# Attention loop and expert blocks: separate semaphores for the query split, an earlier start of scores, and reordered ScalarE and VectorE steps

A Trainium2 kernel in raw Bass, reviewed for correctness before it was run.

## The reference

~~~python
import numpy as np
import jax
import jax.numpy as jnp
def _softmax(x, axis=-1):
    return jax.nn.softmax(x, axis=axis)
def _gelu(x):
    return jax.nn.gelu(x, approximate=True)
def _silu(x):
    return jax.nn.silu(x)
def _sigmoid(x):
    return jax.nn.sigmoid(x)
def _layernorm(x, axis=-1, eps=1e-05):
    m = jnp.mean(x, axis=axis, keepdims=True)
    v = jnp.var(x, axis=axis, keepdims=True)
    return (x - m) / jnp.sqrt(v + eps)
def _scatter_add(tgt, idx, src, axis=0):
    return tgt.at[idx].add(src)
def _segment_sum(src, seg, n):
    return jax.ops.segment_sum(src, seg, n)
kernel_name = 'mk_flamingo_gated_d1_seqx_r4_d37100'
def setup_inputs(seed: int=0):
    np.random.seed(seed)
    _w = jnp.asarray
    def _rec_inputs():
        import jax
        import jax.numpy as jnp
        _rk = jax.random.key(seed)
        x = 7.22e-05 + 1 * jax.random.normal(jax.random.fold_in(_rk, 1), (2, 1024, 256), jnp.float32)
        _lenS = 1024 - jax.random.randint(jax.random.fold_in(_rk, 7), (2,), 0, max(1, 1024 // 4) + 1, jnp.int32)
        _lenS2 = 154 - jax.random.randint(jax.random.fold_in(_rk, 8), (2,), 0, max(1, 154 // 4) + 1, jnp.int32)
        _ctx_1024P = jax.random.normal(jax.random.fold_in(_rk, 11), (2, 16, 256), jnp.float32)
        _ctx_1024c = jax.random.dirichlet(jax.random.fold_in(_rk, 511), 0.3 * jnp.ones((16,), jnp.float32), (2, 154))
        _ctx_1024t = jnp.einsum('bsk,bkd->bsd', _ctx_1024c, _ctx_1024P)
        _ctx_1024t = _ctx_1024t * jax.lax.rsqrt(jnp.mean(jnp.square(_ctx_1024t)) + 1e-12) * 0.953939
        ctx_1024 = 4.13588e-05 + 0.999923 * (_ctx_1024t + 0.3 * jax.random.normal(jax.random.fold_in(_rk, 611), (2, 154, 256), jnp.float32))
        _validS = jnp.arange(1024)[None, :] < _lenS[:, None]
        _validS2 = jnp.arange(154)[None, :] < _lenS2[:, None]
        _causal = jnp.tril(jnp.ones((1024, 1024), dtype=bool))
        mask_BxSxS2_ik1 = jnp.where(jnp.broadcast_to(_validS2[:, None, :], (2, 1024, 154)), 1, 0).astype(jnp.int32)
        _g = jax.random.normal(jax.random.fold_in(_rk, 9001), (2, 1), jnp.float32)
        _g = jnp.sign(_g) * jnp.maximum(jnp.abs(_g), 1.0) + (_g == 0) * 1.0
        g_xattn = _g[0]
        g_ffn = _g[1]
        return (x, ctx_1024, mask_BxSxS2_ik1, g_xattn, g_ffn)
    x, ctx_1024, mask_BxSxS2_ik1, g_xattn, g_ffn = _rec_inputs()
    def _L0_xattn_setup():
        import jax, jax.numpy as jnp
        import numpy as np
        DIM = 256
        NUM_HEADS = 16
        key = jax.random.key(seed)
        ks = jax.random.split(key, 10)
        b, t, s, d = (4, 512, 512, DIM)
        scale = 1.0 / np.sqrt(d)
        return {'q': jax.random.normal(ks[0], (b, t, d), jnp.float32), 'k': jax.random.normal(ks[1], (b, s, d), jnp.float32), 'v': jax.random.normal(ks[2], (b, s, d), jnp.float32), 'attention_mask': jax.random.randint(ks[3], (b, t, s), 0, 2, jnp.int32), 'Wq': jax.random.normal(ks[4], (d, d), jnp.float32) * scale, 'bq': jnp.zeros((d,), jnp.float32), 'Wk': jax.random.normal(ks[5], (d, d), jnp.float32) * scale, 'bk': jnp.zeros((d,), jnp.float32), 'Wv': jax.random.normal(ks[6], (d, d), jnp.float32) * scale, 'bv': jnp.zeros((d,), jnp.float32)}
    _L0_xattn_all = _L0_xattn_setup()
    _L0_xattn_in = {k: v for k, v in _L0_xattn_all.items() if k in ('Wq', 'bq', 'Wk', 'bk', 'Wv', 'bv')}
    del _L0_xattn_all
    def _L0_ffn_setup():
        import jax, jax.numpy as jnp
        import numpy as np
        import math
        N_EMBD = 256
        HIDDEN = 4 * N_EMBD
        N_EXPERTS = 8
        TOP_K = 2
        B, T = (4, 512)
        def new_gelu(x):
            c = math.sqrt(2.0 / math.pi)
            return 0.5 * x * (1.0 + jnp.tanh(c * (x + 0.044715 * x * x * x)))
        def _moe_forward(x, Wfc_s, bfc_s, Wproj_s, bproj_s, Wr, Wfc, bfc, Wproj, bproj):
            Bb, Tt, C = x.shape
            xf = x.reshape(Bb * Tt, C)
            N = Bb * Tt
            shared = new_gelu(xf @ Wfc_s + bfc_s) @ Wproj_s + bproj_s
            logits = xf @ Wr
            probs = jax.nn.softmax(logits, axis=-1)
            topk_p, topk_i = jax.lax.top_k(probs, TOP_K)
            topk_p = topk_p / jnp.sum(topk_p, axis=-1, keepdims=True)
            gate = jnp.zeros((N, N_EXPERTS), dtype=xf.dtype)
            gate = gate.at[jnp.arange(N)[:, None], topk_i].add(topk_p)
            routed = jnp.zeros_like(xf)
            for e in range(N_EXPERTS):
                h = new_gelu(xf @ Wfc[e] + bfc[e]) @ Wproj[e] + bproj[e]
                routed = routed + h * gate[:, e:e + 1]
            return (shared + routed).reshape(Bb, Tt, C)
        key = jax.random.key(seed)
        ks = jax.random.split(key, 10)
        s = 0.02
        return {'x': jax.random.normal(ks[0], (B, T, N_EMBD), dtype=jnp.float32), 'Wfc_s': jax.random.normal(ks[1], (N_EMBD, HIDDEN), dtype=jnp.float32) * s, 'bfc_s': jnp.zeros((HIDDEN,), dtype=jnp.float32), 'Wproj_s': jax.random.normal(ks[2], (HIDDEN, N_EMBD), dtype=jnp.float32) * s, 'bproj_s': jnp.zeros((N_EMBD,), dtype=jnp.float32), 'Wr': jax.random.normal(ks[3], (N_EMBD, N_EXPERTS), dtype=jnp.float32) * s, 'Wfc': jax.random.normal(ks[4], (N_EXPERTS, N_EMBD, HIDDEN), dtype=jnp.float32) * s, 'bfc': jnp.zeros((N_EXPERTS, HIDDEN), dtype=jnp.float32), 'Wproj': jax.random.normal(ks[5], (N_EXPERTS, HIDDEN, N_EMBD), dtype=jnp.float32) * s, 'bproj': jnp.zeros((N_EXPERTS, N_EMBD), dtype=jnp.float32)}
    _L0_ffn_all = _L0_ffn_setup()
    _L0_ffn_in = {k: v for k, v in _L0_ffn_all.items() if k in ('Wfc_s', 'bfc_s', 'Wproj_s', 'bproj_s', 'Wr', 'Wfc', 'bfc', 'Wproj', 'bproj')}
    del _L0_ffn_all
    return {'x': x, 'ctx_1024': ctx_1024, 'mask_BxSxS2_ik1': mask_BxSxS2_ik1, 'g_xattn': g_xattn, 'g_ffn': g_ffn, 'L0_xattn_Wq': _L0_xattn_in['Wq'], 'L0_xattn_bq': _L0_xattn_in['bq'], 'L0_xattn_Wk': _L0_xattn_in['Wk'], 'L0_xattn_bk': _L0_xattn_in['bk'], 'L0_xattn_Wv': _L0_xattn_in['Wv'], 'L0_xattn_bv': _L0_xattn_in['bv'], 'L0_ffn_Wfc_s': _L0_ffn_in['Wfc_s'], 'L0_ffn_bfc_s': _L0_ffn_in['bfc_s'], 'L0_ffn_Wproj_s': _L0_ffn_in['Wproj_s'], 'L0_ffn_bproj_s': _L0_ffn_in['bproj_s'], 'L0_ffn_Wr': _L0_ffn_in['Wr'], 'L0_ffn_Wfc': _L0_ffn_in['Wfc'], 'L0_ffn_bfc': _L0_ffn_in['bfc'], 'L0_ffn_Wproj': _L0_ffn_in['Wproj'], 'L0_ffn_bproj': _L0_ffn_in['bproj']}
def reference(x, ctx_1024, mask_BxSxS2_ik1, g_xattn, g_ffn, L0_xattn_Wq, L0_xattn_bq, L0_xattn_Wk, L0_xattn_bk, L0_xattn_Wv, L0_xattn_bv, L0_ffn_Wfc_s, L0_ffn_bfc_s, L0_ffn_Wproj_s, L0_ffn_bproj_s, L0_ffn_Wr, L0_ffn_Wfc, L0_ffn_bfc, L0_ffn_Wproj, L0_ffn_bproj):
    import jax
    import jax.numpy as jnp
    def _L0_xattn_ref(q, k, v, attention_mask, Wq, bq, Wk, bk, Wv, bv):
        import jax, jax.numpy as jnp
        import numpy as np
        DIM = 256
        NUM_HEADS = 16
        b, t_q, d = q.shape
        _, t_kv, _ = k.shape
        h = NUM_HEADS
        qp = (q @ Wq.T + bq).reshape(b, t_q, h, d // h).transpose(0, 2, 1, 3)
        kp = (k @ Wk.T + bk).reshape(b, t_kv, h, d // h).transpose(0, 2, 1, 3)
        vp = (v @ Wv.T + bv).reshape(b, t_kv, h, d // h).transpose(0, 2, 1, 3)
        scores = jnp.einsum('bhqd,bhkd->bhqk', qp, kp) / jnp.sqrt(jnp.float32(d))
        mask = (attention_mask == 1)[:, None, :, :]
        scores = jnp.where(mask, -jnp.inf, scores)
        attn = jax.nn.softmax(scores, axis=-1)
        out = jnp.einsum('bhqk,bhkd->bhqd', attn, vp)
        return out.transpose(0, 2, 1, 3).reshape(b, t_q, d)
    def _L0_ffn_ref(x, Wfc_s, bfc_s, Wproj_s, bproj_s, Wr, Wfc, bfc, Wproj, bproj):
        import jax, jax.numpy as jnp
        import numpy as np
        import math
        N_EMBD = 256
        HIDDEN = 4 * N_EMBD
        N_EXPERTS = 8
        TOP_K = 2
        B, T = (4, 512)
        def new_gelu(x):
            c = math.sqrt(2.0 / math.pi)
            return 0.5 * x * (1.0 + jnp.tanh(c * (x + 0.044715 * x * x * x)))
        def _moe_forward(x, Wfc_s, bfc_s, Wproj_s, bproj_s, Wr, Wfc, bfc, Wproj, bproj):
            Bb, Tt, C = x.shape
            xf = x.reshape(Bb * Tt, C)
            N = Bb * Tt
            shared = new_gelu(xf @ Wfc_s + bfc_s) @ Wproj_s + bproj_s
            logits = xf @ Wr
            probs = jax.nn.softmax(logits, axis=-1)
            topk_p, topk_i = jax.lax.top_k(probs, TOP_K)
            topk_p = topk_p / jnp.sum(topk_p, axis=-1, keepdims=True)
            gate = jnp.zeros((N, N_EXPERTS), dtype=xf.dtype)
            gate = gate.at[jnp.arange(N)[:, None], topk_i].add(topk_p)
            routed = jnp.zeros_like(xf)
            for e in range(N_EXPERTS):
                h = new_gelu(xf @ Wfc[e] + bfc[e]) @ Wproj[e] + bproj[e]
                routed = routed + h * gate[:, e:e + 1]
            return (shared + routed).reshape(Bb, Tt, C)
        return _moe_forward(x, Wfc_s, bfc_s, Wproj_s, bproj_s, Wr, Wfc, bfc, Wproj, bproj)
    x = x + jnp.tanh(g_xattn[0]) * _L0_xattn_ref(_layernorm(x, axis=-1), ctx_1024, ctx_1024, mask_BxSxS2_ik1, L0_xattn_Wq, L0_xattn_bq, L0_xattn_Wk, L0_xattn_bk, L0_xattn_Wv, L0_xattn_bv)
    x = x + jnp.tanh(g_ffn[0]) * _L0_ffn_ref(_layernorm(x, axis=-1), L0_ffn_Wfc_s, L0_ffn_bfc_s, L0_ffn_Wproj_s, L0_ffn_bproj_s, L0_ffn_Wr, L0_ffn_Wfc, L0_ffn_bfc, L0_ffn_Wproj, L0_ffn_bproj)
    return x
_drawn_inputs = setup_inputs
def setup_inputs(seed=0):
    import zlib
    import numpy as np
    out = dict(_drawn_inputs(seed))
    spreads = {'L0_xattn_bq': (0.0, 0.8),
     'L0_xattn_bk': (0.0, 0.8),
     'L0_xattn_bv': (0.0, 0.1),
     'L0_ffn_bfc_s': (0.0, 0.1),
     'L0_ffn_bproj_s': (0.0, 0.1),
     'L0_ffn_bfc': (0.0, 0.372),
     'L0_ffn_bproj': (0.0, 0.1)}
    factors = {}
    for name, (base, spread) in spreads.items():
        noise = np.random.default_rng([zlib.crc32(name.encode()), seed]).standard_normal(out[name].shape)
        drawn = base * np.exp(spread * noise) if base else spread * noise
        out[name] = jnp.asarray(drawn.astype(out[name].dtype))
    for name, factor in factors.items():
        out[name] = (out[name] * factor).astype(out[name].dtype)
    return out
~~~

## The kernel before

This version passed the check below.

Parts that the change does not touch are left out, as marked.

~~~python
from contextlib import ExitStack
import concourse.bass as bass
from concourse import mybir
FP32 = mybir.dt.float32
FP32R = mybir.dt.float32r
INT32 = mybir.dt.int32
ALU = mybir.AluOpType
ACT = mybir.ActivationFunctionType
AX = mybir.AxisListType
P = 128
B, T, D = 2, 1024, 256
KV = 154
H, HD = 16, 16
NE = 8
TILES = B * T // P
GT = 2
GROUPS = TILES // GT
GN = GT * P
KC = D // P
HALVES = H * HD // P
HH = H // HALVES
HW = HH * KV
HEADS = [(0, 3), (3, 3), (6, 2)]
NCH = -(-HW // P)
CHROWS = [min(P, HW - P * c) for c in range(NCH)]
CHUNKS = [(0, 4), (4, 4), (8, 2)]
STEPS = HALVES * GT
NB = len(HEADS)
UNITS = STEPS * NB
BG = T // GN
LATE_T = 4
LATE_LO = 5
PV_FIRST = {0: (4, 7), 2: (7, 10)}
PV_SECOND = {6: (0, 4), 7: (4, 7), 8: (7, 10)}
FC_UNITS = (2, 3, 4, 5)
KVR = KV - P
MASKED = 1e30
HID = 4 * D
HC = HID // P
PAIRS = HC // 2
TOPK = 2
BT = 2
BN = BT * P
SHARED = TILES // BT
FIRST = 4
BLOCKS = TILES * TOPK // BT + NE - 1
ROWS = BLOCKS * BN
NBLOCKS = SHARED + BLOCKS
LOADS = BLOCKS + 2
PIECES = 4
PT = TILES // PIECES
OUT_PARTS = [(0, PT), (PT, 2 * PT), (2 * PT, 3 * PT), (3 * PT, TILES - BT), (TILES - BT, TILES)]
EPS = 1e-5
SQ = -1.0 / 16.0
def build(nc, x, ctx_kv, mask, g_xattn, g_ffn, wq, bq, wk, bk, wv, bv,
          wfc_s, bfc_s, wproj_s, bproj_s, wr, wfc, bfc, wproj, bproj, out):
    ctx = ExitStack()
    with ctx:
        def sb(name, shape, dt=FP32):
            return ctx.enter_context(nc.sbuf_tensor(name, shape, dt))
        def ps(name):
            return ctx.enter_context(nc.psum_tensor(name, [P, 512], FP32))
        def sem(name):
            return ctx.enter_context(nc.semaphore(name))
        x_rows = nc.dram_tensor("x_rows", [TILES * P, D], FP32, kind="Internal").ap()
        x_sorted = nc.dram_tensor("x_sorted", [ROWS, D], FP32, kind="Internal").ap()
        z_rows = nc.dram_tensor("z_rows", [ROWS, D], FP32, kind="Internal").ap()
        vx = [nc.dram_tensor(f"v_blocks_{n}", [B, HALVES, NCH * P, P], FP32, kind="Internal").ap() for n in ("hi", "lo")]
        X = sb("X", [P, TILES, D])
# ... lines 70 to 109 left out
        def att_sb(name, shape, dt=FP32):
            return attention.enter_context(nc.sbuf_tensor(name, shape, dt))
        kb = att_sb("kb", [P, B, 2, HALVES, HW], FP32R)
        mask_big = att_sb("mask_big", [P, TILES, KV], FP32R)
        vs = [att_sb(f"vs_{n}", [P, HALVES, NCH, P], FP32R) for n in ("hi", "lo")]
        q_hi = att_sb("q_hi", [P, HALVES, GN], FP32R)
        q_lo = att_sb("q_lo", [P, HALVES, GN], FP32R)
# ... lines 117 to 122 left out
        def tmp(name, shape, dt=FP32):
            return early.enter_context(nc.sbuf_tensor(name, shape, dt))
# ... lines 125 to 140 left out
        y2 = att_sb("y2", [P, GT, D])
        y2t_hi = att_sb("y2t_hi", [P, KC, GN], FP32R)
        y2t_lo = att_sb("y2t_lo", [P, KC, GN], FP32R)
        ot = att_sb("ot", [P, HALVES, GN])
        rden = att_sb("rden", [P, GT, HALVES, HH])
# ... lines 146 to 208 left out
        v_ready = sem("v_ready")
        mask_ready = sem("mask_ready")
        kb_ready = [sem("kb_ready_0"), sem("kb_ready_1")]
        tanh_ready = sem("tanh_ready")
        veps_ready = sem("veps_ready")
        rstd_ready = sem("rstd_ready")
        y1_ready = sem("y1_ready")
        y2_ready = sem("y2_ready")
        s_full = sem("s_full")
        s_max = sem("s_max")
        s_free = sem("s_free")
        t_full = sem("t_full")
        t_hi = sem("t_hi")
        t_free = sem("t_free")
        pv_done = sem("pv_done")
        m_full = sem("m_full")
        m_hi = sem("m_hi")
        m_free = sem("m_free")
        ot_done = sem("ot_done")
        dv = sem("dv")
        x_zero = sem("x_zero")
        rows_stored = sem("rows_stored")
        ld_b1 = sem("ld_b1")
        ld_b2 = sem("ld_b2")
        counts_in = sem("counts_in")
        counts_full = sem("counts_full")
        b1_full = sem("b1_full")
        gap_ready = sem("gap_ready")
        e_gap_ready = sem("e_gap_ready")
        blocks_ready = sem("blocks_ready")
        pos_ready = sem("pos_ready")
        scattered = sem("scattered")
        gathered = [sem(f"gathered_{j}") for j in range(PIECES)]
        fc_in = [sem("fc_in_0"), sem("fc_in_1")]
        pj_in = [sem("pj_in_0"), sem("pj_in_1")]
# ... lines 244 to 250 left out
        xt_ready = sem("xt_ready")
        biases_set = sem("biases_set")
        h_full = sem("h_full")
        h_act = sem("h_act")
        h_ready = sem("h_ready")
        y_full = sem("y_full")
        y_evac = sem("y_evac")
        z_out = [sem("z_out_0"), sem("z_out_1")]
        combined = sem("combined")
        out_done = sem("out_done")
        block = ctx.enter_context(nc.Block())
        pv_bank, misc_bank = m_bank
        x_bank, y_bank = t_bank[0], (pv_bank, t_bank[1])
        M_ALL = 5 * GROUPS
        def m_base(g, before):
            return (2, 4, g * 5 - 3)[before]
        def hi_base(g, before):
            return (2, 4, g * 3)[before]
        def unit(v):
            n, i = divmod(v % UNITS, NB)
            return (n, i) + divmod(n, GT)
        def rows(c0, m):
            if CHROWS[c0 + m - 1] == CHROWS[c0]:
                return [(CHROWS[c0], c0, c0 + m)]
            return [(CHROWS[c0], c0, c0 + m - 1), (CHROWS[c0 + m - 1], c0 + m - 1, c0 + m)]
        H0 = PAIRS
        def biases_of(n):
            return 2 if n < FIRST else min(n - FIRST + 3, BLOCKS + 4)
        @block.sync
        def _(sp):
            with nc.allow_non_contiguous_dma(reason="small columns"):
                for i, w in enumerate((wq, wk, wv)):
                    sp.dma_start(w3[:, i], w.rearrange("(o p) i -> p o i", p=P)).then_inc(ld_w, 16)
                sp.dma_start(ctx_a[:, :, :], ctx_kv[:, 0:P, :].rearrange("b p d -> p b d")).then_inc(ld_c, 16)
                sp.dma_start(ctx_b[:, :, :], ctx_kv[:, P:KV, :].rearrange("b p d -> p b d")).then_inc(ld_c, 16)
# ... lines 286 to 340 left out
                def expert(t):
                    return sp.value_load(block_e[0:1, bass.ds(t, 1)], min_val=0, max_val=NE - 1)
                shared_fc = wfc_s.rearrange("(a k) n -> a k n", a=1)
                shared_pj = wproj_s.rearrange("(a k) n -> a k n", a=1)
# ... lines 345 to 373 left out
                def body(t, par, store=True, weights=None):
                    sp.wait_ge(xt_full, t + FIRST + 1)
                    load_x(x_sorted, (t + 1) * BN)
                    pj, fc = weights() if weights else (shared_pj, shared_fc)
                    sp.wait_ge(pj_ready, (t + 2) * PAIRS)
                    load_pj(1 - par, pj)
                    if store:
                        store_z(t - 1, 1 - par)
                    sp.wait_ge(fc_ready, (t + 2) * PAIRS)
                    load_fc(1 - par, fc)
                def routed(t):
                    def weights():
                        e = expert(t)
                        return wproj[bass.ds(e, 1)], wfc[bass.ds(e, 1)]
                    return weights
                body(0, 0, False, routed(2))
                with sp.Fori(0, (BLOCKS - 3) // 2) as i:
# ... lines 391 to 404 left out
        def _(pool):
# ... lines 406 to 409 left out
            pool.sem_inc(s_free, 4)
            pool.sem_inc(t_full, UNITS - NB + 1)
            pool.sem_inc(t_free, 2)
            pool.sem_inc(pv_done, 2)
            pool.sem_inc(m_free, 1)
            pool.sem_inc(ot_done, 1)
            pool.sem_inc(rows_stored, 16)
# ... lines 417 to 423 left out
            nc.gpsimd.affine_select(out=ident[:, :], in_=ident[:, :], compare_op=ALU.not_equal, fill=1.0,
                                    base=0, pattern=[[-1, P]], channel_multiplier=1).then_inc(consts, 1)
            nc.gpsimd.affine_select(out=head_rows[:, :], in_=head_rows[:, :], compare_op=ALU.is_ge, fill=0.0,
                                    base=0, pattern=[[-HD, HH]], channel_multiplier=1).then_inc(c_pool, 1)
            pool.wait_ge(c_pool, 4)
            nc.gpsimd.affine_select(out=head_rows[:, :], in_=head_rows[:, :], compare_op=ALU.is_ge, fill=0.0,
                                    base=HD - 1, pattern=[[HD, HH]], channel_multiplier=-1).then_inc(consts, 1)
            nc.gpsimd.memset(e_const[:, :], 2.718281828459045).then_inc(c_pool, 1)
            nc.gpsimd.memset(ones[:, :], 1.0).then_inc(c_pool, 1)
            nc.gpsimd.memset(before_p[:, :], 1.0).then_inc(c_pool, 1)
            nc.gpsimd.memset(before_e[:, :, :], 1.0).then_inc(c_pool, 1)
            nc.gpsimd.iota(iota_e[:, :], pattern=[[1, NE]], base=0, channel_multiplier=0, allow_small_or_imprecise_dtypes=True).then_inc(c_pool, 1)
            nc.gpsimd.iota(iota_b[:, :], pattern=[[1, BLOCKS]], base=0, channel_multiplier=0, allow_small_or_imprecise_dtypes=True).then_inc(c_pool, 1)
            pool.wait_ge(c_pool, 10)
            nc.gpsimd.affine_select(out=before_p[:, :], in_=before_p[:, :], compare_op=ALU.is_gt, fill=0.0,
                                    base=0, pattern=[[1, P]], channel_multiplier=-1).then_inc(c_pool, 1)
            nc.gpsimd.affine_select(out=before_e[:, :, :], in_=before_e[:, :, :], compare_op=ALU.is_gt, fill=0.0,
                                    base=0, pattern=[[1, NE], [-1, NE]], channel_multiplier=0).then_inc(c_pool, 1)
            with pool.Fori(0, 2 * GROUPS) as n:
                pool.wait_ge(veps_ready, n + 1)
# ... lines 444 to 484 left out
        def _(pe):
# ... lines 486 to 508 left out
            def y_turned(use, y):
                pe.wait_ge(m_free, use + 1)
                for k in range(KC):
                    for j in range(GT):
                        last = nc.tensor.transpose(misc_bank[:, (k * GT + j) * P:(k * GT + j + 1) * P], y[:, j, k * P:(k + 1) * P], ident[:, :])
                last.then_inc(m_full, 1)
            def q_product(use):
                pe.wait_ge(m_free, use + 1)
                for hf in range(HALVES):
                    for k in range(KC):
# ... lines 519 to 534 left out
            def scores(g, b, u):
                n, i, hf, j = unit(u)
                h0, nh = HEADS[i]
                ql, qh = (q[:, hf, j * P:(j + 1) * P] for q in (q_lo, q_hi))
                pe.wait_ge(s_free, g * UNITS + u + 1)
                out = s_bank[u % 4][:, 0:nh * KV]
                cols = slice(h0 * KV, (h0 + nh) * KV)
# ... lines 542 to 548 left out
            def turn(g, v):
                n, i, hf, j = unit(v)
                c0, m = CHUNKS[i]
                pe.wait_ge(s_free, g * UNITS + v + (2 if i < NB - 1 else 1) + 4)
                pe.wait_ge(t_free, g * UNITS + v + 1)
                for c in range(c0, c0 + m):
                    r = CHROWS[c]
# ... lines 556 to 569 left out
            def out_turned(g, use):
                pe.wait_ge(ot_done, g + 1)
                pe.wait_ge(m_free, use + 1)
                for hf in range(HALVES):
                    for j in range(GT):
                        last = nc.tensor.transpose(misc_bank[:, j * D + hf * P:j * D + (hf + 1) * P], ot[:, hf, j * P:(j + 1) * P], ident[:, :])
                last.then_inc(m_full, 1)
            def router_logits(use):
                pe.wait_ge(m_free, use + 1)
                for j in range(GT):
                    for k in range(KC):
                        for i, y in enumerate((y2t_hi, y2t_lo)):
                            last = mm(misc_bank[:, j * 2 * NE:(j + 1) * 2 * NE], y[:, k, j * P:(j + 1) * P],
                                      wr_parts[:, k].rearrange("p a e -> p (a e)"), start=k == 0 and i == 0, stop=k == KC - 1 and i == 1)
                last.then_inc(m_full, 1)
            def body(g, b, b_before, before, more):
                base = m_base(g, before)
                pe.wait_ge(m_free, base + 1)
                for u in range(UNITS):
                    scores(g, b, u)
                    if u == 1 and before == 2:
                        pe.wait_ge(y2_ready, g - 1)
                        y_turned(base, y2)
                    if u == 3 and before == 2:
                        router_logits(base + 1)
                        base += 2
                    if u in PV_FIRST and before:
                        pv(0, *PV_FIRST[u])
                    if u in PV_SECOND and before:
                        if PV_SECOND[u][0] == 0:
                            pv_inputs(b_before, 1, g * UNITS)
                        pv(1, *PV_SECOND[u])
                    if u == 6 and more:
                        pe.wait_ge(y1_ready, g + 2)
                        y_turned(base, y1)
                        base += 1
                    if u == 10 and before:
                        out_turned(g, base)
                        base += 1
                    if u == 11 and more:
                        q_product(base)
                    if u == LATE_T and not before:
                        pe.wait_ge(v_added, 2)
                    if u >= LATE_T or before:
                        turn(g, u - LATE_T)
                pe.wait_ge(ot_done, g + 1)
                pv_inputs(b, 0, g * UNITS + UNITS // 2)
                pv(0, 0, PV_FIRST[0][0])
            pe.wait_ge(kb_ready[0], 2 * HALVES)
# ... lines 619 to 668 left out
            router_logits(M_ALL - 4)
            pv_inputs(B - 1, 1, GROUPS * UNITS)
            turn_x(0)
            pv(1, 0, NCH)
# ... lines 673 to 693 left out
            block_of(FIRST + BLOCKS - 1, BLOCKS, 1)
            with pe.Fori(FIRST + BLOCKS, NBLOCKS - 1) as n:
                block_of(n, LOADS - 1, 0)
            block_of(NBLOCKS - 1, LOADS - 1, 0, False)
        @block.scalar
        def _(act):
            A = nc.scalar.activation
            act.wait_ge(ld_small, 16 * 6)
            A(tg_x[:, :], gate_x[:, :], ACT.Tanh).then_inc(tanh_ready, 1)
            A(tg_f[:, :], gate_f[:, :], ACT.Tanh).then_inc(tanh_ready, 1)
            def hi_of(out, use):
                act.wait_ge(m_full, use + 1)
                A(out, misc_bank[:, :], ACT.Copy).then_inc(m_hi, 1)
            def q_hi_of(use):
                act.wait_ge(m_full, use + 1)
                for hf in range(HALVES):
                    last = A(q_hi[:, hf, :], misc_bank[:, hf * GN:(hf + 1) * GN], ACT.Identity, bias=bq_neg[:, hf:hf + 1])
                last.then_inc(m_hi, 1)
            def kb_low(b, hf):
                for h in range(HH):
                    last = A(kb[:, b, 1, hf, h * KV:(h + 1) * KV], k_lo[:, hf, b, :], ACT.Copy, scale=head_rows[:, h:h + 1])
                last.then_inc(kb_ready[b], 1)
            def exps(g, par, u):
                n, i, hf, j = unit(u)
                h0, nh = HEADS[i]
                if i == 0:
                    act.wait_ge(t_full, g * UNITS + u + 1)
                act.wait_ge(s_max, g * UNITS + u + 1)
                for h in range(h0, h0 + nh):
                    last = A(prob[:, n, h * KV:(h + 1) * KV], s_bank[u % 4][:, (h - h0) * KV:(h - h0 + 1) * KV], ACT.Exp,
                             bias=negmax[:, par, j, hf, h:h + 1], scale=-1.0, accum_out=psums[:, par, j, hf, h:h + 1])
                last.then_inc(s_free, 1)
            def turned_hi(g, v):
                n, i, hf, j = unit(v)
                c0, m = CHUNKS[i]
                if j == 0 and i == 0:
                    act.wait_ge(pv_done, g * 2 + hf + 1)
                act.wait_ge(t_full, g * UNITS + v + 1 + UNITS - NB + 1)
                for r, a, z in rows(c0, m):
                    last = A(pt_hi[0:r, hf, a:z, j * P:(j + 1) * P],
                             t_bank[v % 2][0:r, (a - c0) * P:(z - c0) * P].rearrange("p (c q) -> p c q", q=P), ACT.Copy)
                last.then_inc(t_hi, 1)
            def out_copied(g):
                act.wait_ge(pv_done, g * 2 + 2)
                A(ot[:, :, :], pv_bank[:, :], ACT.Copy).then_inc(ot_done, 1)
            def fc_high(p, slot, arrivals):
                act.wait_ge(fc_in[slot], arrivals * 16)
                cols = slice(p * 2 * P, (p + 1) * 2 * P)
                A(fc_hi[:, :, cols], raw_fc[slot][:, :, cols], ACT.Copy).then_inc(fc_his, 1)
            def pj_high(p, slot, arrivals):
                act.wait_ge(pj_in[slot], arrivals * 32)
                A(pj_hi[slot][:, 2 * p:2 * p + 2, :], raw_pj[slot][:, 2 * p:2 * p + 2, :], ACT.Copy).then_inc(pj_his, 1)
            def body(g, par, before, more, shared_fc=False):
                base = m_base(g, before)
                for u in range(UNITS):
                    exps(g, par, u)
                    if shared_fc and u in FC_UNITS:
                        fc_high(u - FC_UNITS[0], 0, 1)
                    if u == 1 and before == 2:
                        hi_of(y2t_hi[:, :, :], base)
                        base += 2
                    if u == 7 and more:
                        hi_of(y1t_hi[:, :, :], base)
                        base += 1
                    if u == 9 and before:
                        out_copied(g)
                        base += 1
                    if u == 11 and more:
                        q_hi_of(base)
                    if u in (6, 9) and not before:
                        kb_low(1, (u - 6) // 3)
                    if u >= LATE_T or before:
                        turned_hi(g, u - LATE_T)
            for i, w in ((1, wk_t), (2, wv_t)):
                act.wait_ge(prep_full, 1 + i)
                A(w[:, :, :], s_bank[i][:, :], ACT.Copy).then_inc(wkv_ready, 1)
            act.wait_ge(prep_full, 4)
            A(ctx_t[:, 0], s_bank[3][:, 0:B * KV], ACT.Copy).then_inc(ctx_ready, 1)
            act.wait_ge(k_ready, 1)
            A(k_hi[:, :, :, :], k_t[:, :, :, :], ACT.Copy).then_inc(k_hi_ready, 1)
            hi_of(y1t_hi[:, :, :], 0)
            act.wait_ge(k_ready, 2)
            act.wait_ge(consts, 3)
# ... lines 777 to 789 left out
            def split_x(n):
                act.wait_ge(xt_full, n + 1)
                A(xt_hi[:, :, :], x_bank[:, :].rearrange("p (k n) -> p k n", k=KC), ACT.Copy).then_inc(xt_his, 1)
            def hidden(n, par, p, biases):
                if p == 0 and biases is not None:
                    act.wait_ge(biases_set, biases)
# ... lines 796 to 801 left out
            def block_of(n, par, biases, following=None, next_x=True):
# ... lines 803 to 806 left out
                for p in range(PAIRS):
                    hidden(n, par, p, biases)
                    if following and p < 2:
                        pj_high(p + 2, *following)
                if next_x:
                    split_x(n + 1)
                if following:
                    for p in range(PAIRS):
                        fc_high(p, *following)
            hi_of(y2t_hi[:, :, :], M_ALL - 5)
            for u in range(LATE_T):
                turned_hi(GROUPS, u - LATE_T)
            split_x(0)
            for p in range(PAIRS):
                pj_high(p, 0, 1)
            out_copied(GROUPS)
            for p in range(PAIRS):
                hidden(0, 0, p, None)
            hi_of(y2t_hi[:, :, :], M_ALL - 2)
            split_x(1)
            for n in range(1, FIRST):
# ... lines 828 to 835 left out
        def _(dve):
            V = nc.vector
# ... lines 838 to 844 left out
                for j in range(GT):
                    last = V.bn_stats(stats[:, j, :], tile(j))
                link(last)
                V.memset(wait_taker[:, :], 0.0)
                for j in range(GT):
                    last = V.bn_aggr(mv[:, j, :], stats[:, j, :])
                link(last)
                V.tensor_scalar(veps[:, :], mv[:, :, 1], EPS, None, ALU.add).then_inc(veps_ready, 1)
            def norm(tile, n, out, ready):
                dve.wait_ge(rstd_ready, n)
                for j in range(GT):
                    last = V.tensor_scalar(out[:, j, :], tile(j), mv[:, j, 0:1], rstd[:, j:j + 1],
                                           ALU.subtract, ALU.mult)
                last.then_inc(ready, 1)
            def lo_of(out, hi, n):
                dve.wait_ge(m_hi, n)
                V.tensor_tensor(out, misc_bank[:, :], hi.bitcast(FP32), ALU.subtract).then_inc(m_free, 1)
            def q_lo_of(n):
                dve.wait_ge(m_hi, n)
                for hf in range(HALVES):
                    last = V.scalar_tensor_tensor(q_lo[:, hf, :], misc_bank[:, hf * GN:(hf + 1) * GN], bq_neg[:, hf:hf + 1],
                                                  q_hi[:, hf, :].bitcast(FP32), ALU.add, ALU.subtract)
                last.then_inc(m_free, 1)
            def kb_high(b, hf):
                V.tensor_tensor(kb[:, b, 0, hf, :].rearrange("p (h k) -> p h k", k=KV),
                                k_hi[:, hf, b:b + 1, :].bitcast(FP32).to_broadcast([P, HH, KV]),
                                head_rows[:, :].unsqueeze(2).to_broadcast([P, HH, KV]), ALU.mult).then_inc(kb_ready[b], 1)
            def maxima(g, par, u):
                n, i, hf, j = unit(u)
                h0, nh = HEADS[i]
                dve.wait_ge(s_full, g * UNITS + u + 1)
                V.tensor_reduce(negmax[:, par, j, hf, h0:h0 + nh], s_bank[u % 4][:, 0:nh * KV].rearrange("p (h k) -> p h k", k=KV),
                                axis=AX.X, op=ALU.min).then_inc(s_max, 1)
            def turned_lo(g, v):
                n, i, hf, j = unit(v)
                c0, m = CHUNKS[i]
                dve.wait_ge(t_hi, g * UNITS + v + 1)
                for r, a, z in rows(c0, m):
                    cols = slice(j * P, (j + 1) * P)
                    last = V.tensor_tensor(pt_lo[0:r, hf, a:z, cols],
# ... lines 885 to 894 left out
            def group_out(g, use):
                dve.wait_ge(m_full, use + 1)
                V.tensor_tensor(att[:, :, :].rearrange("p t (h d) -> p t h d", d=HD),
                                misc_bank[:, :].rearrange("p (t h d) -> p t h d", t=GT, d=HD),
                                rden_all.unsqueeze(3).to_broadcast([P, GT, H, HD]), ALU.mult).then_inc(m_free, 1)
                dve.wait_ge(m_free, use + 2)
                xg = X[:, bass.ds(g * GT, GT), :]
                link(V.scalar_tensor_tensor(xg, att[:, :, :], tg_x[:, 0:1], xg, ALU.mult, ALU.add))
            def tiles_of(g):
                return lambda j: X[:, bass.ds(g * GT + j, 1), :]
            def second_norm(g, power):
                dve.wait_ge(rows_stored, g * 16 + 16)
# ... lines 907 to 912 left out
            def body(g, par, before, more, shared_fc=False):
                base, hi = m_base(g, before), hi_base(g, before)
                for u in range(UNITS):
                    maxima(g, par, u)
                    if u == 0 and before == 2:
                        second_norm(g - 2, g * 2)
                    if u == 2 and before == 2:
                        lo_of(y2t_lo[:, :, :], y2t_hi[:, :, :], hi + 1)
                        hi += 1
                    if u == 4 and before == 2:
                        logits_of(g - 2, base + 1)
                        base += 2
                    if u == 3 and more:
                        norm_stats(tiles_of(g + 1))
                    if u == 5 and more:
                        norm(tiles_of(g + 1), g * 2 + 1 if before else 2, y1, y1_ready)
                    if u == 6 and before:
                        denominators(1 - par)
                    if u == 8 and more:
                        lo_of(y1t_lo[:, :, :], y1t_hi[:, :, :], hi + 1)
                        base += 1
                        hi += 1
                    if u == 10 and before:
                        group_out(g - 1, base)
                    if u == 11 and more:
                        q_lo_of(hi + 1)
                    if u in (6, 9) and not before:
                        kb_high(1, (u - 6) // 3)
                    if u >= LATE_LO or before:
                        turned_lo(g, u - LATE_LO)
                    if shared_fc and u - 1 in FC_UNITS:
                        fc_low(u - 1 - FC_UNITS[0], 0, 0)
                    if u == 11 and before:
                        norm_stats(tiles_of(g - 1))
            def logits_of(g, use):
                dve.wait_ge(m_full, use + 1)
                sums = misc_bank[:, 0:GT * 2 * NE].rearrange("p (t a e) -> p t e a", t=GT, a=2)
                V.tensor_reduce(logits[:, bass.ds(g * GT, GT), :], sums, axis=AX.X, op=ALU.add).then_inc(m_free, 1)
            dve.wait_ge(ld_x, 16)
            norm_stats(lambda j: X[:, j, :])
            dve.wait_ge(consts, 2)
            V.tensor_copy(ident_r[:, :], ident[:, :])
            dve.wait_ge(ld_small, 16 * 6)
            V.tensor_scalar(bq_neg[:, :], bq_col[:, :], SQ, None, ALU.mult)
            norm(lambda j: X[:, j, :], 1, y1, y1_ready)
            dve.wait_ge(prep_full, 1)
            link(V.tensor_scalar(wq_hi[:, :, :], s_bank[0][:, :], SQ, None, ALU.mult))
            V.scalar_tensor_tensor(wq_lo[:, :, :], s_bank[0][:, :], SQ, wq_hi[:, :, :].bitcast(FP32), ALU.mult, ALU.subtract).then_inc(wq_ready, 1)
            dve.wait_ge(prep_full, 5)
            V.tensor_copy(ctx_t[:, 1], t_bank[0][:, 0:B * KV]).then_inc(ctx_ready, 1)
            for hf, bank in enumerate((t_bank[1], pv_bank)):
                dve.wait_ge(prep_full, 6 + hf)
                last = V.tensor_scalar(k_t[:, hf], bank[:, 0:B * KV].rearrange("p (b k) -> p b k", b=B), bk_col[:, hf:hf + 1], None, ALU.add)
            last.then_inc(k_ready, 1)
            lo_of(y1t_lo[:, :, :], y1t_hi[:, :, :], 1)
            dve.wait_ge(k_hi_ready, 1)
            V.tensor_tensor(k_lo[:, :, :, :], k_t[:, :, :, :], k_hi[:, :, :, :].bitcast(FP32), ALU.subtract).then_inc(k_ready, 1)
            dve.wait_ge(consts, 3)
            kb_high(0, 0)
            q_lo_of(2)
            kb_high(0, 1)
            dve.wait_ge(ld_m, 16)
            V.tensor_scalar(mask_big[:, :, :], mask_i[:, :, :], 1.0, MASKED, ALU.is_equal, ALU.mult).then_inc(mask_ready, 1)
            dve.wait_ge(b1_full, 1)
            link(V.tensor_copy(b1_t[:, :], pv_bank[:, 0:(NE + 1) * HC]))
            for par in range(2):
                V.tensor_copy(b1_now[:, par, :], b1_t[:, NE * HC:])
            for i, (f, bank, r) in enumerate(((v_f, t_bank[0], P), (vr_f, t_bank[1], KVR))):
                dve.wait_ge(prep_full, 8 + i)
                for b in range(B):
                    last = V.tensor_tensor(f[:, b], bank[0:r, b * D:(b + 1) * D], bv_row[0:r, :], ALU.add)
                if i == 0:
                    last.then_inc(v_added, 1)
            last.then_inc(v_added, 1)
            link(V.tensor_copy(wr_parts[:, :, 0, :], wr_raw[:, :, :]))
            V.tensor_tensor(wr_parts[:, :, 1, :], wr_raw[:, :, :], wr_parts[:, :, 0, :].bitcast(FP32), ALU.subtract)
            for i, (f, h, l) in enumerate(((v_f, v_hi, v_lo), (vr_f, vr_hi, vr_lo))):
# ... lines 990 to 993 left out
            NORM, LINKS = 2, 9
# ... lines 995 to 1013 left out
            def split_x(n):
                dve.wait_ge(xt_his, n + 1)
                V.tensor_tensor(xt_lo[:, :, :], x_bank[:, :].rearrange("p (k n) -> p k n", k=KC), xt_hi[:, :, :].bitcast(FP32),
                                ALU.subtract).then_inc(xt_ready, 1)
            def hidden(n, p, between=None):
                pair = slice(2 * p, 2 * p + 2)
                dve.wait_ge(h_act, n * PAIRS + p + 1 + H0)
# ... lines 1021 to 1027 left out
                V.tensor_tensor(ht_lo[:, pair, :], h_f[:, p], ht_hi[:, pair, :].bitcast(FP32), ALU.subtract).then_inc(h_ready, 1)
            def outputs(n, par, i):
                dve.wait_ge(y_full, n * BT + i + 2)
                V.tensor_tensor(y_sb[:, par, i, :], y_bank[i][:, 0:D], b2_now[:, par, :], ALU.add).then_inc(y_evac, 1)
            def add_shared(n, par):
                dve.wait_ge(y_evac, n * BT + BT + BT)
                t = (n if n < FIRST else n - BLOCKS) * BT
                return V.scalar_tensor_tensor(X[:, t:t + BT, :], y_sb[:, par], tg_f[:, 0:1], X[:, t:t + BT, :], ALU.mult, ALU.add)
            def block_of(n, par, biases, own=None, following=None, next_x=True, stored=None, job=None, job_last=None):
                def pj(p):
                    if following:
                        pj_low(p, *following)
                if own:
                    fc_low(PAIRS - 1, *own)
                pj(0)
                pj(1)
                hidden(n, 0, lambda: pj(2))
                hidden(n, 1, lambda: pj(3))
                hidden(n, 2)
                hidden(n, 3)
                if next_x:
                    split_x(n + 1)
                if job:
                    job()
                if following:
                    fc_low(0, *following)
                    fc_low(1, *following)
                if stored is not None:
                    dve.wait_ge(z_out[par], stored * 16 + 16)
                if job_last:
                    job_last()
                dve.wait_ge(biases_set, biases)
                outputs(n, par, 0)
                if following:
                    fc_low(2, *following)
                outputs(n, par, 1)
            def best(t0, t1):
                for t in range(t0, t1):
                    last = V.max(top[:, t, :], logits[:, t, :])
                link(last)
                for t in range(t0, t1):
                    last = V.max_index(top_i[:, t, :], top[:, t, :], logits[:, t, :])
                return last
            def choices():
                link(best(TILES - GT, TILES))
# ... lines 1073 to 1104 left out
                link(V.tensor_reduce(pos_f[:, :, :], work[:, :, :, :], axis=AX.X, op=ALU.add))
                link(V.tensor_scalar(none_f[:, :, :], none_f[:, :, :], -float(ROWS), float(ROWS), ALU.mult, ALU.add))
                V.tensor_tensor(pos[:, :, :], pos_f[:, :, :], none_f[:, :, :], ALU.add).then_inc(pos_ready, 1)
                link(V.tensor_tensor(passed[:, :, :], end[:, :].unsqueeze(1).to_broadcast([P, BLOCKS, NE]),
                                     iota_b[:, :].unsqueeze(2).to_broadcast([P, BLOCKS, NE]), ALU.is_le))
                link(V.tensor_reduce(block_f[:, :], passed[:, :, :], axis=AX.X, op=ALU.add))
                V.tensor_scalar(block_e[:, :], block_f[:, :], float(NE - 1), None, ALU.min).then_inc(blocks_ready, 1)
            def gates_of():
                dve.wait_ge(e_gap_ready, 1)
                link(V.tensor_scalar(gap[:, :], e_gap[:, :], 1.0, None, ALU.add))
                link(V.reciprocal(gap[:, :], gap[:, :]))
                link(V.tensor_scalar(gates[:, 0, :], gap[:, :], tg_f[:, 0:1], None, ALU.mult))
                link(V.tensor_tensor(gates[:, 1, :], gates[:, 0, :], e_gap[:, :], ALU.mult))
            dve.wait_ge(c_pool, 12)
            second_norm(GROUPS - 2, 2 * GROUPS - 1)
            for u in range(LATE_LO):
                turned_lo(GROUPS, u - LATE_LO)
            lo_of(y2t_lo[:, :, :], y2t_hi[:, :, :], 3 * GROUPS - 1)
            split_x(0)
            denominators(1)
            for p in range(PAIRS):
                pj_low(p, 0, 0)
            logits_of(GROUPS - 2, M_ALL - 4)
            dve.wait_ge(m_free, M_ALL - 2)
            best(0, TILES - GT)
            group_out(GROUPS - 1, M_ALL - 3)
            norm_stats(tiles_of(GROUPS - 1))
            hidden(0, 0)
            second_norm(GROUPS - 1, 2 * GROUPS)
            for p in range(1, PAIRS):
                hidden(0, p)
            lo_of(y2t_lo[:, :, :], y2t_hi[:, :, :], 3 * GROUPS)
            split_x(1)
            dve.wait_ge(biases_set, biases_of(0))
            outputs(0, 0, 0)
            logits_of(GROUPS - 1, M_ALL - 1)
            dve.wait_ge(m_free, M_ALL + 1)
            choices()
            outputs(0, 0, 1)
            places()
            add_shared(0, 0)
            block_of(1, 1, biases_of(1))
            add_shared(1, 1)
            for n in range(2, FIRST - 1):
                block_of(n, n % 2, biases_of(n), job=gates_of if n == 2 else None)
                add_shared(n, n % 2)
            block_of(FIRST - 1, 1, biases_of(FIRST - 1), None, (1, 1))
            link(add_shared(FIRST - 1, 1))
            links = sum(count)
# ... lines 1154 to 1168 left out
            for n in range(FIRST + BLOCKS, NBLOCKS):
                m = n - FIRST - BLOCKS
                par = n % 2
                block_of(n, par, biases_of(n), (LOADS - 1, 0) if m == 0 else None, None, n < NBLOCKS - 1, (BLOCKS + 1 - par) // 2,
                         job=(lambda: combine(m - 1)) if m > 0 else None,
                         job_last=(lambda: combine(PIECES - 1)) if n == NBLOCKS - 1 else None)
                last = add_shared(n, par)
                if n == NBLOCKS - 1:
                    last.then_inc(combined, 1)
                else:
                    link(last)
    return nc
_INS = ['x', 'ctx_1024', 'mask_BxSxS2_ik1', 'g_xattn', 'g_ffn', 'L0_xattn_Wq', 'L0_xattn_bq', 'L0_xattn_Wk', 'L0_xattn_bk',
        'L0_xattn_Wv', 'L0_xattn_bv', 'L0_ffn_Wfc_s', 'L0_ffn_bfc_s', 'L0_ffn_Wproj_s', 'L0_ffn_bproj_s', 'L0_ffn_Wr',
        'L0_ffn_Wfc', 'L0_ffn_bfc', 'L0_ffn_Wproj', 'L0_ffn_bproj']
_OUTS = [((B, T, D), 'float32')]
def kernel(**inputs):
# ... lines 1186 to 1191 left out
    for name in _INS:
        a = _np.ascontiguousarray(inputs[name])
        arrays[f"in_{name}_dram"] = a
        args.append(nc.dram_tensor(f"in_{name}_dram", a.shape, _mybir.dt.from_np(a.dtype), kind="ExternalInput").ap())
    for i, (shape, dtype) in enumerate(_OUTS):
        dt = _mybir.dt.from_np(_np.dtype(dtype))
        args.append(nc.dram_tensor(f"out_{i}_dram", shape, dt, kind="ExternalOutput").ap())
    build(nc, *args)
    r = _run(nc, [arrays], core_ids=[0])
    return r.results[0]["out_0_dram"]
~~~

## The change

The change lets TensorE start a group's scores as soon as the first half of the low query part is written, instead of waiting until both halves are done. The query's high part gets its own semaphore `q_his`, the first low half signals `q_first`, and the full `m_free` wait moves to where the second half of the heads begins. ScalarE evacuates the PV result ahead of the exponentials of unit 9, so the output transpose can start sooner. In the expert blocks the last low part of the next projection weights is computed after the four hidden pairs, so that it no longer delays them.

~~~diff
--- before.py
+++ after.py
@@ -222,8 +222,10 @@
         t_free = sem("t_free")
         pv_done = sem("pv_done")
         m_full = sem("m_full")
         m_hi = sem("m_hi")
+        q_his = sem("q_his")
+        q_first = sem("q_first")
         m_free = sem("m_free")
         ot_done = sem("ot_done")
         dv = sem("dv")
         x_zero = sem("x_zero")
@@ -264,9 +266,9 @@
         M_ALL = 5 * GROUPS
         def m_base(g, before):
             return (2, 4, g * 5 - 3)[before]
         def hi_base(g, before):
-            return (2, 4, g * 3)[before]
+            return (1, 2, g * 2 - 1)[before]
         def unit(v):
             n, i = divmod(v % UNITS, NB)
             return (n, i) + divmod(n, GT)
         def rows(c0, m):
@@ -583,10 +585,12 @@
                                       wr_parts[:, k].rearrange("p a e -> p (a e)"), start=k == 0 and i == 0, stop=k == KC - 1 and i == 1)
                 last.then_inc(m_full, 1)
             def body(g, b, b_before, before, more):
                 base = m_base(g, before)
-                pe.wait_ge(m_free, base + 1)
+                pe.wait_ge(q_first, g + 1)
                 for u in range(UNITS):
+                    if u == UNITS // 2 and before < 2:
+                        pe.wait_ge(m_free, base + 1)
                     scores(g, b, u)
                     if u == 1 and before == 2:
                         pe.wait_ge(y2_ready, g - 1)
                         y_turned(base, y2)
@@ -707,9 +711,9 @@
             def q_hi_of(use):
                 act.wait_ge(m_full, use + 1)
                 for hf in range(HALVES):
                     last = A(q_hi[:, hf, :], misc_bank[:, hf * GN:(hf + 1) * GN], ACT.Identity, bias=bq_neg[:, hf:hf + 1])
-                last.then_inc(m_hi, 1)
+                last.then_inc(q_his, 1)
             def kb_low(b, hf):
                 for h in range(HH):
                     last = A(kb[:, b, 1, hf, h * KV:(h + 1) * KV], k_lo[:, hf, b, :], ACT.Copy, scale=head_rows[:, h:h + 1])
                 last.then_inc(kb_ready[b], 1)
@@ -745,8 +749,10 @@
                 A(pj_hi[slot][:, 2 * p:2 * p + 2, :], raw_pj[slot][:, 2 * p:2 * p + 2, :], ACT.Copy).then_inc(pj_his, 1)
             def body(g, par, before, more, shared_fc=False):
                 base = m_base(g, before)
                 for u in range(UNITS):
+                    if u == 9 and before:
+                        out_copied(g)
                     exps(g, par, u)
                     if shared_fc and u in FC_UNITS:
                         fc_high(u - FC_UNITS[0], 0, 1)
                     if u == 1 and before == 2:
@@ -755,9 +761,8 @@
                     if u == 7 and more:
                         hi_of(y1t_hi[:, :, :], base)
                         base += 1
                     if u == 9 and before:
-                        out_copied(g)
                         base += 1
                     if u == 11 and more:
                         q_hi_of(base)
                     if u in (6, 9) and not before:
@@ -858,13 +863,15 @@
                 last.then_inc(ready, 1)
             def lo_of(out, hi, n):
                 dve.wait_ge(m_hi, n)
                 V.tensor_tensor(out, misc_bank[:, :], hi.bitcast(FP32), ALU.subtract).then_inc(m_free, 1)
-            def q_lo_of(n):
-                dve.wait_ge(m_hi, n)
+            def q_lo_of(g):
+                dve.wait_ge(q_his, g + 1)
                 for hf in range(HALVES):
                     last = V.scalar_tensor_tensor(q_lo[:, hf, :], misc_bank[:, hf * GN:(hf + 1) * GN], bq_neg[:, hf:hf + 1],
                                                   q_hi[:, hf, :].bitcast(FP32), ALU.add, ALU.subtract)
+                    if hf == 0:
+                        last.then_inc(q_first, 1)
                 last.then_inc(m_free, 1)
             def kb_high(b, hf):
                 V.tensor_tensor(kb[:, b, 0, hf, :].rearrange("p (h k) -> p h k", k=KV),
                                 k_hi[:, hf, b:b + 1, :].bitcast(FP32).to_broadcast([P, HH, KV]),
@@ -934,9 +941,9 @@
                         hi += 1
                     if u == 10 and before:
                         group_out(g - 1, base)
                     if u == 11 and more:
-                        q_lo_of(hi + 1)
+                        q_lo_of(g + 1)
                     if u in (6, 9) and not before:
                         kb_high(1, (u - 6) // 3)
                     if u >= LATE_LO or before:
                         turned_lo(g, u - LATE_LO)
@@ -968,9 +975,9 @@
             dve.wait_ge(k_hi_ready, 1)
             V.tensor_tensor(k_lo[:, :, :, :], k_t[:, :, :, :], k_hi[:, :, :, :].bitcast(FP32), ALU.subtract).then_inc(k_ready, 1)
             dve.wait_ge(consts, 3)
             kb_high(0, 0)
-            q_lo_of(2)
+            q_lo_of(0)
             kb_high(0, 1)
             dve.wait_ge(ld_m, 16)
             V.tensor_scalar(mask_big[:, :, :], mask_i[:, :, :], 1.0, MASKED, ALU.is_equal, ALU.mult).then_inc(mask_ready, 1)
             dve.wait_ge(b1_full, 1)
@@ -1041,11 +1048,12 @@
                     fc_low(PAIRS - 1, *own)
                 pj(0)
                 pj(1)
                 hidden(n, 0, lambda: pj(2))
-                hidden(n, 1, lambda: pj(3))
+                hidden(n, 1)
                 hidden(n, 2)
                 hidden(n, 3)
+                pj(3)
                 if next_x:
                     split_x(n + 1)
                 if job:
                     job()
@@ -1118,9 +1126,9 @@
             dve.wait_ge(c_pool, 12)
             second_norm(GROUPS - 2, 2 * GROUPS - 1)
             for u in range(LATE_LO):
                 turned_lo(GROUPS, u - LATE_LO)
-            lo_of(y2t_lo[:, :, :], y2t_hi[:, :, :], 3 * GROUPS - 1)
+            lo_of(y2t_lo[:, :, :], y2t_hi[:, :, :], 2 * GROUPS - 1)
             split_x(0)
             denominators(1)
             for p in range(PAIRS):
                 pj_low(p, 0, 0)
@@ -1132,9 +1140,9 @@
             hidden(0, 0)
             second_norm(GROUPS - 1, 2 * GROUPS)
             for p in range(1, PAIRS):
                 hidden(0, p)
-            lo_of(y2t_lo[:, :, :], y2t_hi[:, :, :], 3 * GROUPS)
+            lo_of(y2t_lo[:, :, :], y2t_hi[:, :, :], 2 * GROUPS)
             split_x(1)
             dve.wait_ge(biases_set, biases_of(0))
             outputs(0, 0, 0)
             logits_of(GROUPS - 1, M_ALL - 1)
~~~

## The check

The check is the build for the chip, then a run in the instruction-level simulator with its race detector on. The run must end, and the outputs must be finite and agree with the reference within bounds. The ways it can end:

A. it passes
B. a data race: two accesses to the same memory (SBUF, PSUM or DRAM) that nothing orders, a PSUM bank conflict among them
C. a semaphore race: a wait that different increments can meet, or an increment or clear that is not ordered with a wait and can change what the wait sees
D. deadlock or hang: instructions wait on each other for ever, whether the build finds the cycle, the simulator stops, or the run times out
E. NaN or inf turns up in an output or on the way
F. wrong values: finite, but they differ from the reference by more than the check allows
G. a read of memory that was never written or still holds another tile's data, or an access out of bounds
H. the build refuses the kernel: no space, an operand or instruction that the hardware rules do not allow, or a check of the builder such as low-precision accumulation
I. the chip stops the program with an error

## The review, before the run

**Early start of scores.** With the constants given, `UNITS` is 12 and `unit(u)` gives hf=0 for u 0..5 and hf=1 for u 6..11. `scores` reads only `q[:, hf, ...]`, so units 0..5 need the first halves of `q_hi` and `q_lo`.
- `q_first` is raised by the hf=0 VectorE instruction. It follows `dve.wait_ge(q_his, g + 1)`, and `q_his` is raised after ScalarE's second half. One wait therefore covers both operands.
- Second half, `before < 2`: `pe.wait_ge(m_free, base + 1)` stands before `scores` at u=6, and `base` is still unmodified there (2 or 4). The wait values 3 and 5 require uses 0..1 and 0..3 to be freed, given Pool's initial 1.
- Second half, `before == 2`: `y_turned(base, y2)` at u=1 makes the same wait, well before u=6.

The new wait is weaker than the old one by exactly one VectorE instruction, the hf=1 subtraction. It reads `misc_bank` and `q_hi[:, 1]` and writes `q_lo[:, 1]`. In that window TensorE writes the score, PV and turn banks. Every TensorE write to `misc_bank` shown still begins with `pe.wait_ge(m_free, use + 1)`, so there is neither a bank conflict nor a byte overlap. VectorE's `maxima` still comes after it in program order.

**Reuse of q.** ScalarE rewrites `q_hi` only after `m_full` of the next `q_product`, which TensorE issues after `scores` of u=11. VectorE follows through `q_his`. The single buffers stay safe.

**Counts.**
- `q_his` and `q_first` gain 1 in the prelude and 1 in each of groups 0..6, 8 in all. Body g waits for g+1, at most 8. `q_lo_of(g + 1)` waits for g+2.
- `m_hi` now counts only `hi_of`: prelude 1, group 0 gives 2, group 1 gives 3. Group g≥2 gives 2g (y2) and 2g+1 (y1). Group 7 gives only 14, and the tail gives 15 and 16.
- `hi_base` is `(1, 2, g * 2 - 1)`, so the waits are 2, 3, 2g and 2g+1. The tail waits are `2 * GROUPS - 1` = 15 and 16. All match.
- `m_free` and `m_full` counts do not change. In ScalarE's body `base += 1` stays at u=9, so `q_hi_of(base)` names the same use.
- Each new semaphore has a single incrementing engine, and no increment can run a group ahead of its wait.

**`out_copied` before `exps` at u=9.** It waits for `pv_done >= 2g+2`, which `pv(1, 7, 10)` supplies in TensorE's u=8.
- ScalarE's own u=8 already ends in `turned_hi(g, 4)`. That needs `turn(g, 4)`, which TensorE issues after that `pv` call. The moved wait adds no new dependency, so no cycle arises.
- TensorE reaches that point with `s_free` 12g+9, which needs only exps 0..4, and `t_free` 12g+4, which needs `turned_lo` through 1.
- `ot` is rewritten after `out_turned` of the previous group, since `pv_done` comes later in TensorE's order. `pv_bank` is rewritten only after `ot_done`.

**`pj(3)` after `hidden(n, 3)`.** The order of pj 0..3 is kept, so `pj_ready` counts mean the same.
- ScalarE issues `pj_high(3)` after its own `hidden` for p=1, so a later reader is only safer.
- `following` is the next block's weight slot, so the current block's hidden pairs should not need it.
- Sync's `pj_ready` wait of `(t + 2) * PAIRS` is met in the preceding block. VectorE's `z_out` wait still comes after `pj(3)`, so the load and store chain stays acyclic.
- `hidden(n, 2)` already runs without `between`, so calling `hidden(n, 1)` that way is an established form.

**Shapes, numerics, build.** Operands, dtypes and arithmetic do not change. Two more semaphores are small against the 256 per core that the Trainium skill's overview states, of which some are reserved. The new wait values are affine in `g`, like the existing ones.

**Least trust.** The omitted lines deserve it most: another wait on `m_hi` there would now be stale, and TensorE's block schedule is unseen. The visible TensorE consumers of high parts order themselves through `m_free` or `q_first`, and none of the visible TensorE code needs `m_hi`. The old totals (22 after group 7, then 23 and 24) match the visible `hi_of` and `q_hi_of` calls, with one prelude `q_hi_of`. That leaves no room for a hidden incrementer.

Chances: A 93%, B 2.5%, C 1%, D 2%, E 0.2%, F 0.6%, G 0.3%, H 0.3%, I 0.1%.
Forecast: A

## The result

The version passed the check.

## Which parts matter

Each of these was run through the same check:

- the change without its part at lines 587 to 711 (from `pe.wait_ge(m_free, base + 1)`) of the kernel before: deadlocked ("DeadlockException: Deadlock detected! / simulate(): machine quiescent with 20 timeline(s) still parked — deadlock: /   core 0 I-3663: parked on SemWait { wait: SyncWait { sync_type: semaphore, id: 119, ant_name: Some("v_added"), wait_mode: sem_ge_imm, wait_value: Some(1), wait_reg: None }, receive_overhead_ns: 8 }")
- the change without its part at lines 862 to 867 (from `def q_lo_of(n):`) of the kernel before: failed with a data race ("PsumBankConflict: PSUM bank conflict (core 0): PE WRITE(misc_1) and the earlier DVE READ(misc_1) both use PSUM bank 7, partitions 0-31, and nothing orders them: the earlier instruction is DVE instruction #20 and engine PE is only synchronized with DVE instructions through #17. Two engines may not access one 2048-byte PSUM bank within the same 32-partition quadrant at the same time, reads included and whether or not their bytes overlap (here partitions 0-127 on DVE and 0-127 on PE): the bank is one single-ported RAM per partition and the hardware does not")

## Why

**Half-query handoff.** `unit(u)` gives hf=0 for u 0..5. `scores` slices `q[:, hf, ...]`, so those units need only the first halves.
- In `q_lo_of(g)` VectorE waits `dve.wait_ge(q_his, g + 1)`, which ScalarE raises after both high halves. VectorE then raises `q_first` on its hf=0 instruction.
- TensorE's `pe.wait_ge(q_first, g + 1)` therefore covers both operands.
- The hf=1 half is covered by `pe.wait_ge(m_free, base + 1)` at u=6 when `before < 2`. When `before == 2`, `y_turned(base, y2)` at u=1 makes the same wait.
- The code also shows an indirect order. `scores` at u=4 needs `s_free` 12g+5, which with the initial 4 includes `exps` 0 of that group. That waits on `maxima` 0, which VectorE issues after `q_lo_of`. Whether the u=6 wait is needed was not run.

**The high-part semaphores must change together.** The first run with a part left out decides this. It left out lines 587 to 711, so `q_hi_of` still raised `m_hi` and nothing raised `q_his`.
- In VectorE's order, `q_lo_of(0)` stands first and both `last.then_inc(v_added, 1)` stand later.
- VectorE parks at `q_his >= 1`, which has no incrementer, so `v_added` stays 0.
- The tool names a wait on `v_added` for 1. That wait is downstream: the visible TensorE wait is for 2, and the line of the named one is left out.
- The part also carries the TensorE waits, but this deadlock says nothing about them.

**The new argument of `q_lo_of` matters.** The second run left out lines 862 to 867, so the callee still read `dve.wait_ge(m_hi, n)` while the prelude called `q_lo_of(0)`.
- A wait for 0 is met at once, so VectorE read `misc_bank` before the query product was complete.
- The visible wait of `q_product` is for an earlier `m_free`, which does not cover that read. The detector reported an unordered TensorE write after a VectorE read of that bank.
- The full version waits for `q_his >= 1`, which follows ScalarE's reading of the product.
- If the left-out part also held the `q_first` increment, TensorE would later have parked too. The race came first.

**The `m_hi` counts.** Only `hi_of` raises it now: the prelude gives 1, groups 0 and 1 give 2 and 3, and group g≥2 gives 2g and 2g+1. Group 7 stops at 14 and the tail gives 15 and 16.
- `(1, 2, g * 2 - 1)` plus one gives waits of 2, 3 and 2g, and the next step gives 2g+1. The tail waits `2 * GROUPS - 1` and `2 * GROUPS` are 15 and 16.
- Keeping `g * 3` would make group 2 wait for 7 when only 4 can have come. That would deadlock (not run).

**`out_copied` before `exps` at u=9.** ScalarE's u=8 already ends in `turned_hi(g, 4)`, fed by `turn(g, 4)`, which TensorE issues after `pv(1, 7, 10)`. The moved wait adds no dependency on `exps` 9. `base += 1` stayed at u=9, so `q_hi_of(base)` still names the right use.

**`pj(3)` after `hidden(n, 3)`.** It prepares the following block's weights, and the order of pj 0..3 is unchanged.

**Not settled.** No run isolates the `out_copied` move, the `pj(3)` move, the `hi_base` table or the u=6 wait. The bodies of `pv`, `pv_inputs`, `pj_low` and TensorE's expert blocks are left out above, so for them the pass itself is the evidence.

## On a chip

No run on a chip is shown. The Trainium skill's PSUM page states that the hardware does not arbitrate accesses to one bank and quadrant, but raises an error and can return wrong data. The earlier start of scores therefore rests on the `m_free` and `q_first` waits holding at real timing, which the race detector's pass supports but no device run confirms.

## The review in hindsight

The forecast was right. The deciding step was measuring how much the wait had been weakened: "The new wait is weaker than the old one by exactly one VectorE instruction, the hf=1 subtraction." The review then closed that window by showing that `misc_bank` is still guarded by `m_free` and that the second halves are read only from u=6 on.

The second deciding step was the recount of `m_hi` against the new `hi_base`, up to the tail values 15 and 16. Comparing the old totals 22, 23 and 24 with the visible calls was a good check for hidden incrementers.

The two runs with a part left out confirm that `q_his` and the new `q_lo_of` wait must go together. The review treated them that way in its counts, though it did not say what each would cost if missing. Its statement that `pv(1, 7, 10)` supplies `pv_done` is an inference, because the body of `pv` is left out. No real flaw is shown.

## What to carry to other kernels

When one shared semaphore is split in two, move the incrementer, the waiter and every wait value that counted the old total together. The runs show that moving the waiter without the incrementer parks an engine, and that a new small argument fed to the old semaphore can make a wait for 0 that orders nothing.
When a wait is replaced by an earlier one, list exactly which instructions it no longer covers. For each, find the line that orders it with the next access, read or write, that another engine makes to the same PSUM bank, with the next writer of anything it reads or writes, and with the next reader of its output.
In a deadlock report, the named wait may lie downstream: look for a wait earlier in the holder's code order that nothing can meet.
